# A change to a kernel

A Trainium2 kernel in Tile for eight cores. Each change is traced through the code before it is run; then its result is given, and at the end why.

## The inputs

From the reference program:

~~~python
kernel_name = 'mk_adaln_ffn_d1_seqx_r4_41576d'
~~~

The reference program's inputs, by name, type and shape, before any split over the cores:

~~~text
x: bfloat16 [2, 1024, 256]
cond_1024: bfloat16 [2, 256]
L0_cond_Wx: bfloat16 [256, 256]
L0_cond_Wh: bfloat16 [256, 256]
L0_cond_b: bfloat16 [256]
L0_ffn_shared_w1: bfloat16 [1024, 256]
L0_ffn_shared_w2: bfloat16 [256, 1024]
L0_ffn_experts_w1: bfloat16 [8, 1024, 256]
L0_ffn_experts_w2: bfloat16 [8, 256, 1024]
L0_ffn_gate_w: bfloat16 [8, 256]
~~~

## The kernel

This version passes the check below. Parts that the changes do not touch are left out, as marked.

~~~python
import contextlib
from concourse import mybir, bass
from concourse.masks import make_identity
from concourse.libnrt import PhysicalAddress, get_dma_mask_from_physical, logical_to_physical_core_id
ACT = mybir.ActivationFunctionType
ALU = mybir.AluOpType
BF = mybir.dt.bfloat16
HF = mybir.dt.float16
F32 = mybir.dt.float32
U32 = mybir.dt.uint32
I32 = mybir.dt.int32
AX = mybir.AxisListType
AXES = ("core_a", "core_b", "hbm")
L = 8
HL = L // 2
W = 15
NTOK = 256
NC = NTOK // L
NCH = NC + 1
HALO = 24
HC = HALO // L
CAPS = (176, 128, 96, 80, 80, 72, 56, 48)
GROUPS = ((0, 3), (1, 5, 6), (2, 4, 7))
GSIZE = [sum(CAPS[r] for r in g) for g in GROUPS]
GOFF = [256 * g for g in range(3)]
OFF = {r: GOFF[gi] + sum(CAPS[q] for q in g[:g.index(r)]) for gi, g in enumerate(GROUPS) for r in g}
WARM_RMS = 2.0 ** -9
NXC = HC + NC
def input_shard_spec():
    return {
        "L0_ffn_experts_w1": (AXES, None, None),
        "L0_ffn_experts_w2": (AXES, None, None),
        "L0_ffn_shared_w1": (AXES, None),
        "L0_ffn_shared_w2": (None, AXES),
    }
def kernel(tc, ins, outs):
# ... lines 37 to 39 left out
    G8 = [list(range(8))]
# ... lines 41 to 48 left out
        tc.manual_schedule(engines={mybir.EngineType.PE, mybir.EngineType.Activation, mybir.EngineType.DVE}),
    ):
        xn = cp.tile([128, 2, 256], BF, name="xn")
        xh = cp.tile([HALO, 256], BF, name="xh")
        wx = cp.tile([128, 2, 256], BF, name="wx")
        wh = cp.tile([128, 2, 256], BF, name="wh")
        cond = cp.tile([2, 256], BF, name="cond")
        auxw = cp.tile([128, 256], BF, name="auxw")
        gw = cp.tile([8, 256], BF, name="gw")
        w1n = [cp.tile([128, 4, 256], BF, name=f"w1n{i}") for i in range(2)]
        w2n = [cp.tile([128, 2, 512], BF, name=f"w2n{i}") for i in range(2)]
        s1n = cp.tile([128, 256], BF, name="s1n")
        s2n = cp.tile([128, 2, 128], BF, name="s2n")
        warm = cp.tile([128, 1], F32, name="warm")
        dz = cp.tile([128, 512], BF, name="dz")
# ... lines 64 to 80 left out
        ident = cp.tile([128, 128], BF, name="ident")
        make_identity(nc, ident[:])
        identH = cp.tile([128, 128], HF, name="identH")
        nc.gpsimd.tensor_copy(identH[:], ident[:])
        iota8 = cp.tile([128, 8], HF, name="iota8")
        nc.gpsimd.iota(iota8[:], [[1, 8]], base=0, channel_multiplier=0, allow_small_or_imprecise_dtypes=True)
        iotaS = cp.tile([128, 256], HF, name="iotaS")
        nc.gpsimd.iota(iotaS[:], [[1, 256]], base=-1024, channel_multiplier=0, allow_small_or_imprecise_dtypes=True)
        ones = cp.tile([128, 128], BF, name="ones")
        nc.gpsimd.memset(ones[:], 1.0)
        upper0 = cp.tile([128, 128], BF, name="upper0")
        nc.gpsimd.affine_select(out=upper0[:], in_=ones[:], compare_op=ALU.is_gt, fill=0.0, base=0, pattern=[[1, 128]], channel_multiplier=-1)
        upper = cp.tile([128, 128], BF, name="upper")
        nc.gpsimd.affine_select(out=upper[:], in_=upper0[:], compare_op=ALU.not_equal, fill=-1024.0, base=0, pattern=[[1, 128]], channel_multiplier=-1)
        tbl = cp.tile([128, 8], F32, name="tbl")
# ... lines 96 to 98 left out
        msk = cp.tile([128, 1], F32, name="msk")
        sel = cp.tile([2, 1], BF, name="sel")
        tbl2 = cp.tile([2, 8], F32, name="tbl2")
        nc.gpsimd.iota(tbl2[:], [[1, 8]], base=0, channel_multiplier=-4, allow_small_or_imprecise_dtypes=True)
        condT = cp.tile([128, 2], HF, name="condT")
        aux = cp.tile([128, 2, NXC, HL], BF, name="aux")
# ... lines 105 to 109 left out
        xT = cp.tile([128, 2, 2, NXC, HL], BF, name="xT")
        gwT = cp.tile([128, 2, 8], BF, name="gwT")
        H = cp.tile([128, 2, 2, NCH, HL], HF, name="H")
        hwarm = cp.tile([128, 2, NCH], HF, name="hwarm")
        ssend = cp.tile([128, 512], BF, name="ssend")
        wsend = cp.tile([128, 4, 1024], BF, name="wsend")
        srecv = cp.tile([128, 8, 512], BF, name="srecv")
        wrecv = [cp.tile([128, 8, 1024], BF, name=f"wrecv{j}") for j in range(4)]
        osend = cp.tile([128, 2, 256], BF, name="osend")
        orecv = [cp.tile([128, 7, 256], BF, name=f"orecv{n}") for n in range(2)]
        P = cp.tile([128, 2, 768], HF, name="P")
        nc.gpsimd.memset(P[:, :, 736:768], 0.0)
        slot_no = cp.tile([128, 6], F32, name="slot_no")
        nc.gpsimd.iota(slot_no[:], [[128, 6]], base=0, channel_multiplier=1, allow_small_or_imprecise_dtypes=True)
        owner = cp.tile([128, 6, 8], F32, name="owner")
        below = cp.tile([128, 6, 8], F32, name="below")
        caps = cp.tile([128, 8], F32, name="caps")
        for r in range(8):
            nc.gpsimd.memset(caps[:, r:r + 1], float(CAPS[r]))
            nc.gpsimd.tensor_scalar(below[:, :, r], slot_no[:], float(OFF[r] + CAPS[r]), None, op0=ALU.is_lt)
            nc.gpsimd.tensor_scalar(owner[:, :, r], slot_no[:], float(OFF[r]), None, op0=ALU.is_ge)
        nc.gpsimd.tensor_tensor(owner[:], owner[:], below[:], op=ALU.mult)
        iota16 = cp.tile([128, 8], F32, name="iota16")
        nc.gpsimd.iota(iota16[:], [[1, 8]], base=0, channel_multiplier=0, allow_small_or_imprecise_dtypes=True)
        nc.gpsimd.tensor_scalar(iota16[:], iota16[:], 1.0 / 16, None, op0=ALU.mult)
        for n in range(2):
            nc.gpsimd.memset(orecv[n][:], 0.0)
        dps = pmp.tile([128, 512], F32, name="dps", tag="pm")
        for i in range(7):
            nc.tensor.matmul(dps[:], lhsT=dz[:, 0:128], rhs=dz[:], start=True, stop=True)
        for n in range(2):
            px = p1p.tile([128, 2, 128], BF, name="pxt", tag="p1")
            for k in range(2):
                nc.tensor.transpose(px[:, k, :], xn[:, n, k * 128:(k + 1) * 128], ident[:])
            for k in range(2):
                (nc.vector.tensor_copy if n == 0 else nc.scalar.copy)(xT[:, k, :, HC + n * NC // 2:HC + (n + 1) * NC // 2, :], px[:, k, :].rearrange("p (c n l) -> p n c l", n=2, l=HL))
        px = p1p.tile([128, 2, 32], BF, name="pxh", tag="p1")
        for k in range(2):
            nc.tensor.transpose(px[:, k, 0:HALO], xh[:, k * 128:(k + 1) * 128], ident[0:HALO, 0:HALO])
        pc = pmp.tile([128, 512], F32, name="pc", tag="pm")
        for k in range(2):
            nc.tensor.matmul(pc[:, k:k + 1], lhsT=cond[:, k * 128:(k + 1) * 128], rhs=sel[:], start=True, stop=True)
        for k in range(2):
            nc.vector.tensor_scalar(xT[:, k, :, 0:HC, :], px[:, k, 0:HALO].rearrange("p (c n l) -> p n c l", n=2, l=HL), msk[:, 0:1], None, op0=ALU.mult)
        nc.vector.tensor_copy(condT[:], pc[:, 0:2])
        dps = pmp.tile([128, 512], F32, name="dps2", tag="pm")
        state = {}
        def job_shared():
            p = p1p.tile([128, 1024], BF, name="pts", tag="p1")
            for k in range(2):
                nc.tensor.transpose(p[:, k * 128:(k + 1) * 128], s1n[:, k * 128:(k + 1) * 128], ident[:])
            for k in range(2):
                nc.tensor.transpose(p[:, 256 + k * 128:256 + (k + 1) * 128], s2n[:, k, :], ident[:])
            nc.vector.tensor_copy(ssend[:], p[:, 0:512])
        def job_w(j, half):
            def f():
                if half == 0:
                    state[j] = p1p.tile([128, 1024], BF, name="ptw", tag="p1")
                    for k in range(2):
                        for i in range(2):
                            nc.tensor.transpose(state[j][:, k * 256 + i * 128:k * 256 + (i + 1) * 128], w1n[j // 2][:, 2 * (j % 2) + i, k * 128:(k + 1) * 128], ident[:])
                else:
                    p = state[j]
                    for i in range(2):
                        for k in range(2):
                            nc.tensor.transpose(p[:, 512 + i * 256 + k * 128:512 + i * 256 + (k + 1) * 128], w2n[j // 2][:, k, (2 * (j % 2) + i) * 128:(2 * (j % 2) + i + 1) * 128], ident[:])
                    nc.vector.tensor_copy(wsend[:, j, :], p[:])
            return f
        def job_gate():
            p = p1p.tile([128, 1024], BF, name="ptg", tag="p1")
            for k in range(2):
                nc.tensor.transpose(p[:, k * 8:(k + 1) * 8], gw[:, k * 128:(k + 1) * 128], ident[0:8, 0:8])
            nc.vector.tensor_copy(gwT[:], p[:, 0:16].rearrange("p (k e) -> p k e", k=2))
        m8 = cp.tile([128, 2, 8], F32, name="m8")
        ix = cp.tile([128, 2, 8], U32, name="ix")
        oh = cp.tile([128, 2, 2, 8], BF, name="oh")
        ohr = cp.tile([128, 2, 2, 8], BF, name="ohr")
        posb = cp.tile([128, 2, 8], F32, name="posb")
        cnt = cp.tile([128, 8], F32, name="cnt")
        csort = cp.tile([128, 8], F32, name="csort")
        cexp = cp.tile([128, 8], U32, name="cexp")
        htok = cp.tile([128, 2, 256], HF, name="htok")
        acts = cp.tile([128, 8, NC, 2, HL], BF, name="acts")
        def hsl(k, n):
            return H[:, k, n, 1:, :].rearrange("p c l -> p (c l)")
        def logits(n):
            p = p1p.tile([128, 8], F32, name="pl", tag="p1")
            for k in range(2):
                nc.tensor.matmul(p[:], lhsT=hsl(k, n), rhs=gwT[:, k, :], start=(k == 0), stop=(k == 1))
            nc.vector.max(m8[:, n, :], p[:])
            nc.vector.max_index(ix[:, n, :], m8[:, n, :], p[:])
            nc.vector.tensor_tensor(oh[:, n, :, :], iota8[:].unsqueeze(1).broadcast_to([128, 2, 8]), ix[:, n, 0:2].unsqueeze(2).broadcast_to([128, 2, 8]), op=ALU.is_equal)
        def tok(n):
            p = p1p.tile([128, 256], HF, name="pht", tag="p1")
            for k in range(2):
                nc.tensor.transpose(p[:, k * 128:(k + 1) * 128], hsl(k, n), identH[:])
            nc.scalar.copy(htok[:, n, :], p[:])
        def rank_experts():
            p = p1p.tile([128, 8], F32, name="pk", tag="p1")
            for n in range(2):
                for j in range(2):
                    nc.tensor.matmul(p[:], lhsT=ones[:], rhs=oh[:, n, j, :], start=(n == 0 and j == 0), stop=(n == 1 and j == 1))
            nc.vector.tensor_tensor(cnt[:], p[:], iota16[:], op=ALU.add)
            nc.vector.max(csort[:], cnt[:])
            nc.vector.max_index(cexp[:], csort[:], cnt[:])
            nc.vector.tensor_tensor(ohr[:], cexp[:].unsqueeze(1).unsqueeze(1).broadcast_to([128, 2, 2, 8]), ix[:, :, 0:2].unsqueeze(3).broadcast_to([128, 2, 2, 8]), op=ALU.is_equal)
        def slots():
            p = p1p.tile([128, 2, 8], F32, name="pp", tag="p1")
            for j in range(2):
                nc.tensor.matmul(p[:, 0, :], lhsT=upper[:], rhs=ohr[:, 0, j, :], start=(j == 0), stop=(j == 1), skip_group_check=True)
            for j in range(2):
                nc.tensor.matmul(p[:, 1, :], lhsT=ones[:], rhs=ohr[:, 0, j, :], start=False, stop=False, skip_group_check=True)
            for j in range(2):
                nc.tensor.matmul(p[:, 1, :], lhsT=upper[:], rhs=ohr[:, 1, j, :], start=False, stop=(j == 1), skip_group_check=True)
            nc.vector.tensor_copy(posb[:], p[:])
        def onehots(g):
            for n in range(2):
                for r in GROUPS[g]:
                    nc.vector.tensor_scalar(P[:, n, OFF[r]:OFF[r] + CAPS[r]], iotaS[:, 0:CAPS[r]], posb[:, n, r:r + 1], None, op0=ALU.is_equal)
        def shared1(n, i2, pool=p1p, tag="p1"):
            p = pool.tile([128, 2, 128], F32, name="ps", tag=tag)
            for i in range(2):
                for k in range(2):
                    nc.tensor.matmul(p[:, i, :], lhsT=srecv[:, 2 * i2 + i, k * 128:(k + 1) * 128], rhs=hsl(k, n), start=(k == 0), stop=(k == 1))
            nc.scalar.activation(acts[:, 2 * i2:2 * i2 + 2, :, n, :], p[:].rearrange("p i (c l) -> p i c l", l=HL), ACT.Silu)
        def gather_weights():
            with tc.collective(replica_groups=G8, shared_outs=[srecv[:]] + [w[:] for w in wrecv], sems=5) as cc:
                cc.remote_dma_broadcast_einops(srecv[:], ssend[:], remote_sem=cc.sems[4], repeat="R p f -> S p R f")
                for j in range(4):
                    cc.remote_dma_broadcast_einops(wrecv[j][:], wsend[:, j, :], remote_sem=cc.sems[j], repeat="R p f -> S p R f")
                cc.wait_inc(cc.sems[4], 16, acquire=[srecv[:]])
                for j in range(4):
                    cc.wait_inc(cc.sems[j], 16, acquire=[wrecv[j][:]])
        with tc.psum_pool(name="px", bufs=2) as pxp:
            groups = {}
            def bulk_parts(lo0, hi0, cuts):
                t = pxp.tile([128, 2, 512], F32, name="px")
                for st in range(lo0, hi0):
                    groups[st] = (t, st - lo0)
                parts = []
                for lo, hi in zip(cuts[:-1], cuts[1:]):
                    q = lo // L
                    n, a, b = lo % L // HL, lo % HL, lo % HL + hi - lo
                    for m in range(2):
                        def part(m=m, lo=lo, hi=hi, n=n, a=a, b=b):
                            o = t[:, m, (lo - lo0) * NCH:(hi - lo0) * NCH].rearrange("p (l c) -> p l c", c=NCH)
                            ms = slice(m * 128, (m + 1) * 128)
                            nc.tensor.matmul(o, lhsT=auxw[:, ms], rhs=aux[:, n, q:q + NCH, a:b].rearrange("p c l -> p l c"), start=(lo == lo0), stop=False, skip_group_check=True)
                            for k in range(2):
                                nc.tensor.matmul(o, lhsT=wx[:, k, ms], rhs=xT[:, k, n, q:q + NCH, a:b].rearrange("p c l -> p l c"), start=False, stop=(k == 1), skip_group_check=True)
                        parts.append(part)
                return parts
            fill = {}
            def add(s, f):
                fill.setdefault(s, []).append(f)
            def dummy(cols):
                def f():
                    nc.tensor.matmul(dps[:, 0:cols], lhsT=dz[:, 0:128], rhs=dz[:, 0:cols], start=True, stop=True)
                return f
# ... lines 269 to 279 left out
                add(9 + 2 * i, job_w(i + 1, 0))
                add(10 + 2 * i, job_w(i + 1, 1))
            add(15, job_gate)
            add(14, gather_weights)
            state["po"] = None
            def residual():
                state["po"] = po = pmp.tile([128, 2, 256], F32, name="po", tag="pm")
                for n in range(2):
                    nc.tensor.matmul(po[:, n, :], lhsT=ident[:], rhs=xn[:, n, :], start=(n == 0), stop=False, skip_group_check=True)
            for i in range(15, 20):
                add(i, dummy(256))
                add(i, dummy(128))
            add(19, residual)
            s0 = HALO - HL
            add(s0, lambda: logits(0))
            add(s0, lambda: tok(0))
            for i in range(4):
                add(s0 + i, lambda i=i: shared1(0, i))
            hprev = None
            for s in range(HALO - W - L, HALO):
                q, r = divmod(s, L)
# ... lines 301 to 312 left out
                if r == 0 and q < HC:
                    for m in range(2):
                        for k in range(2):
                            nc.tensor.matmul(t[:, m, col * NCH + HC - q:col * NCH + HC - q + 1], lhsT=wh[:, k, m * 128:(m + 1) * 128], rhs=condT[:, k:k + 1], start=False, stop=True, skip_group_check=True)
                if s >= HALO - L:
                    n, a = divmod(r, HL)
                    dst = H[:, :, n, :, a]
                    hprev = lambda k, n=n, a=a: H[:, k, n, :, a]
                else:
                    hn = hwarm if s == HALO - L - 1 else wp.tile([128, 2, NCH], HF, name="hn")
                    dst = hn[:]
                    hprev = lambda k, hn=hn: hn[:, k, :]
                nc.scalar.activation(dst, t[:, :, col * NCH:(col + 1) * NCH], ACT.Tanh)
                for f in fill.get(s, []):
                    f()
        po = state["po"]
        th = cp.tile([128, 2, 1], F32, name="th")
        def shared2(n):
            for h in range(8):
                nc.tensor.matmul(po[:, n, :], lhsT=acts[:, h, n * NC // 2:(n + 1) * NC // 2, :, :].rearrange("p c n l -> p (c n l)"), rhs=srecv[:, h, 256:512], start=False, stop=False, skip_group_check=True)
        with tc.psum_pool(name="pz", bufs=4, reuse_waits="tile") as pzp:
            logits(1)
            nc.vector.tensor_tensor(th[:], m8[:, :, 0:1], m8[:, :, 1:2], op=ALU.subtract)
            shared1(1, 0, pzp, "pz")
            tok(1)
            rank_experts()
            nc.scalar.activation(th[:], th[:], ACT.Tanh, scale=0.5)
            for i in range(1, 4):
                shared1(1, i, pzp, "pz")
            slots()
            shared2(0)
        dw = cp.tile([128, 2, NC], F32, name="dw")
        dq = cp.tile([128, 2, NC], BF, name="dq")
        nc.gpsimd.tensor_tensor(dw[:], H[:, :, 1, 0:NC, HL - 1], hwarm[:, :, 1:NCH], op=ALU.subtract)
        nc.gpsimd.tensor_tensor(dq[:], dw[:], dw[:], op=ALU.mult)
        ov = cp.tile([1, 8], F32, name="ov")
        osort = cp.tile([1, 8], F32, name="osort")
        osorti = cp.tile([1, 8], I32, name="osorti")
        oidx = cp.tile([1, 8], U32, name="oidx")
        wmax = cp.tile([1, 1], F32, name="wmax")
        fsend = cp.tile([1, 16], F32, name="fsend")
        frecv = cp.tile([1, 8, 16], F32, name="frecv")
        fsum = cp.tile([1, 1], F32, name="fsum")
        fail = cp.tile([1, 1], I32, name="fail")
        def checks():
            p = p1p.tile([128, NC], F32, name="pck", tag="p1")
# ... lines 359 to 361 left out
            nc.vector.max(osort[:], ov[:])
            nc.vector.max_index(oidx[:], osort[:], ov[:])
            nc.vector.tensor_copy(osorti[:], osort[:])
            nc.vector.tensor_reduce(out=wmax[:], in_=p[0:1, :], axis=AX.X, op=ALU.max)
            nc.vector.tensor_scalar(fsend[:], wmax[:].broadcast_to([1, 16]), 256.0 * WARM_RMS ** 2, None, op0=ALU.is_le)
            with tc.collective(replica_groups=G8, shared_outs=[frecv[:]], sems=1) as cc:
                cc.remote_dma_broadcast_einops(frecv[:], fsend[:], remote_sem=cc.sems[0], repeat="R p f -> S p R f")
                cc.wait_inc(cc.sems[0], 16, acquire=[frecv[:]])
        def check_result():
            nc.vector.tensor_reduce(out=fsum[:], in_=frecv[:, :, 0], axis=AX.X, op=ALU.add)
            nc.vector.tensor_scalar(fail[:], fsum[:], -1.0, 8.0, op0=ALU.mult, op1=ALU.add)
        with tc.psum_pool(name="py", bufs=1, reuse_waits="tile") as pyp:
            _, ranked = nc.values_load_multi_w_load_instructions(cexp[0:1, 0:8], engines=[mybir.EngineType.DVE, mybir.EngineType.Activation], min_val=0, max_val=7, skip_runtime_bounds_check_because="max_index over eight values returns 0 to 7")
            wr = {}
            def fetch(j, ranks, copy=nc.vector.tensor_copy):
                for r in ranks:
                    wr[j, r] = t = wrp.tile([128, 1024], BF, name="wr")
                    copy(t[:], wrecv[j][:, bass.ds(ranked[r], 1), :].rearrange("p e f -> p (e f)"))
            xe = cp.tile([128, 2, 768], HF, name="xe")
            pg = {}
            def gather(g):
                pg[g] = p = p1p.tile([128, 2, 256], F32, name="pg", tag="p1")
                for n in range(2):
                    for k in range(2):
                        nc.tensor.matmul(p[:, k, 0:GSIZE[g]], lhsT=htok[:, n, k * 128:(k + 1) * 128], rhs=P[:, n, GOFF[g]:GOFF[g] + GSIZE[g]], start=(n == 0 and k == 0), stop=(n == 1), skip_group_check=True)
            def packed(g, k, copy):
                copy(xe[:, k, GOFF[g]:GOFF[g] + GSIZE[g]], pg[g][:, k, 0:GSIZE[g]])
            g12 = cp.tile([128, 2, 2], F32, name="g12")
            gt1 = cp.tile([128, 2, 8], F32, name="gt1")
            gate = cp.tile([128, 2, 8], HF, name="gate")
            gsw = cp.tile([128, 6, 8], F32, name="gsw")
            gs = cp.tile([128, 6], F32, name="gs")
            G = cp.tile([128, 6, NC, 2, HL], HF, name="G")
            def gates():
                nc.vector.tensor_scalar(g12[:, :, 0:1], th[:], 0.5, 0.5, op0=ALU.mult, op1=ALU.add)
                nc.vector.tensor_scalar(g12[:, :, 1:2], th[:], -0.5, 0.5, op0=ALU.mult, op1=ALU.add)
                for n in range(2):
                    nc.vector.tensor_scalar(gt1[:, n, :], ohr[:, n, 0, :], g12[:, n, 0:1], None, op0=ALU.mult)
                    nc.vector.scalar_tensor_tensor(gate[:, n, :], ohr[:, n, 1, :], g12[:, n, 1:2], gt1[:, n, :], op0=ALU.mult, op1=ALU.add)
            def slot_gates():
                p = p1p.tile([128, 6, 8], F32, name="pgs", tag="p1")
                for t in range(6):
                    for n in range(2):
                        nc.tensor.matmul(p[:, t, :], lhsT=P[:, n, t * 128:(t + 1) * 128], rhs=gate[:, n, :], start=(t == 0 and n == 0), stop=(n == 1), skip_group_check=True)
                nc.vector.tensor_tensor(gsw[:], p[:], owner[:], op=ALU.mult)
                nc.vector.tensor_reduce(out=gs[:], in_=gsw[:], axis=AX.X, op=ALU.add)
            def slot_rows(t0, t1):
                p = p1p.tile([128, t1 - t0, 2, 128], HF, name="ppt", tag="p1")
                for t in range(t0, t1):
                    for n in range(2):
                        nc.tensor.transpose(p[:, t - t0, n, :], P[:, n, t * 128:(t + 1) * 128], identH[:])
                for n in range(2):
                    nc.scalar.copy(G[:, t0:t1, :, n, :], p[:, :, n, :].rearrange("p t (c l) -> p t c l", l=HL))
            posx = cp.tile([128, 2, 8], HF, name="posx")
            def overflow_ffn(op, rk):
                pe = op.tile([128, 2, 1], HF, name="pe")
                ge = op.tile([128, 2, 1], F32, name="ge")
                we = op.tile([128, 4, 1024], BF, name="we")
                P2 = op.tile([128, 2, 128], HF, name="P2")
                Pg2 = op.tile([128, 2, 128], HF, name="Pg2")
                xe2 = op.tile([128, 2, 128], HF, name="xe2")
                a2 = op.tile([128, 8, 128], BF, name="a2")
                yb2 = op.tile([128, 256], BF, name="yb2")
                G2 = op.tile([128, NC, 2, HL], HF, name="G2")
# ... lines 426 to 433 left out
                p = p1p.tile([128, 2, 128], F32, name="o1", tag="p1")
# ... lines 435 to 438 left out
                p = p1p.tile([128, 2, 128], HF, name="o2", tag="p1")
                for n in range(2):
                    nc.tensor.transpose(p[:, n, :], Pg2[:, n, :], identH[:])
                nc.vector.tensor_copy(G2[:].rearrange("p c n l -> p n c l"), p[:].rearrange("p n (c l) -> p n c l", l=HL))
                for j in range(4):
                    p = p1p.tile([128, 2, 128], F32, name="o3", tag="p1")
# ... lines 445 to 448 left out
                p = p1p.tile([128, 256], F32, name="o4", tag="p1")
                for h in range(8):
                    nc.tensor.matmul(p[:], lhsT=a2[:, h, :], rhs=we[:, h // 2, 512 + (h % 2) * 256:512 + (h % 2 + 1) * 256], start=(h == 0), stop=(h == 7))
                nc.vector.tensor_copy(yb2[:], p[:])
                for n in range(2):
                    nc.tensor.matmul(po[:, n, :], lhsT=G2[:, n * NC // 2:(n + 1) * NC // 2, :, :].rearrange("p c n l -> p (c n l)"), rhs=yb2[:], start=False, stop=False, skip_group_check=True)
            def overflow(i, op=None):
                excess = nc.values_load(osorti[0:1, i:i + 1], min_val=-256, max_val=NTOK)
                with contextlib.ExitStack() as st:
                    st.enter_context(tc.If(excess > 0))
                    if i == 0:
                        op = st.enter_context(tc.sbuf_pool(name="ov", bufs=1))
                        nc.vector.tensor_tensor(posx[:], posb[:], caps[:].unsqueeze(1).broadcast_to([128, 2, 8]), op=ALU.subtract)
                    if i < 2:
                        rk = nc.values_load(oidx[0:1, i:i + 1], engines=[mybir.EngineType.DVE], min_val=0, max_val=7)
                        overflow_ffn(op, rk)
                        overflow(i + 1, op)
                    else:
                        with tc.For_i(2, 4) as i2:
                            rk = nc.values_load(oidx[0:1, bass.ds(i2, 1)], engines=[mybir.EngineType.DVE], min_val=0, max_val=7)
                            overflow_ffn(op, rk)
            y = [pyp.tile([128, 2, 256], F32, name=f"y{g}") for g in range(3)]
            yT = cp.tile([128, 3, 2, 256], BF, name="yT")
            yb = cp.tile([128, 6, 256], BF, name="yb")
            def w1(j, g):
                p = p1p.tile([128, 2, 256], F32, name="pw", tag="p1")
                first = True
                for r in GROUPS[g]:
                    o = OFF[r] - GOFF[g]
                    for i in range(2):
                        for k in range(2):
                            nc.tensor.matmul(p[:, i, o:o + CAPS[r]], lhsT=wr[j, r][:, k * 256 + i * 128:k * 256 + (i + 1) * 128], rhs=xe[:, k, OFF[r]:OFF[r] + CAPS[r]], start=first, stop=(k == 1), skip_group_check=True)
                            first = False
                a = wp.tile([128, 2, 256], BF, name="a")
                nc.scalar.activation(a[:, :, 0:GSIZE[g]], p[:, :, 0:GSIZE[g]], ACT.Silu)
                return a
            def w2(j, g, a):
                first = j == 0
                for r in GROUPS[g]:
                    o = OFF[r] - GOFF[g]
                    for i in range(2):
                        for m in range(2):
                            nc.tensor.matmul(y[g][:, m, o:o + CAPS[r]], lhsT=wr[j, r][:, 512 + i * 256 + m * 128:512 + i * 256 + (m + 1) * 128], rhs=a[:, i, o:o + CAPS[r]], start=first, stop=(j == 3 and i == 1), skip_group_check=True)
                            first = False
                if j == 3:
                    nc.vector.tensor_copy(yT[:, g, 0, 0:GSIZE[g]], y[g][:, 0, 0:GSIZE[g]])
                    nc.scalar.copy(yT[:, g, 1, 0:GSIZE[g]], y[g][:, 1, 0:GSIZE[g]])
            def rows(t):
                return min(128, GSIZE[t // 2] - 128 * (t % 2))
            def back(g):
                p = p1p.tile([128, 2, 256], BF, name="pb", tag="p1")
                for t in (2 * g, 2 * g + 1):
                    u = 128 * (t % 2)
                    for m in range(2):
                        nc.tensor.transpose(p[0:rows(t), t % 2, m * 128:(m + 1) * 128], yT[:, g, m, u:u + rows(t)], ident[:])
                for t in (2 * g, 2 * g + 1):
                    n = rows(t)
                    if t % 2 == 0:
                        nc.vector.tensor_scalar(yb[0:n, t, :], p[0:n, t % 2, :], gs[0:n, t:t + 1], None, op0=ALU.mult)
                    else:
                        nc.scalar.activation(yb[0:n, t, :], p[0:n, t % 2, :], ACT.Copy, scale=gs[0:n, t:t + 1])
            def combine(g, n):
                for t in (2 * g, 2 * g + 1):
                    q = rows(t)
                    nc.tensor.matmul(po[:, n, :], lhsT=G[0:q, t, n * NC // 2:(n + 1) * NC // 2, :, :].rearrange("p c n l -> p (c n l)"), rhs=yb[0:q, t, :], start=False, stop=(t == 5), skip_group_check=True)
            dve, act = nc.vector.tensor_copy, nc.scalar.copy
            fetch(0, (0,), act)
            onehots(0)
            gather(0)
            onehots(1)
            packed(0, 0, dve)
            packed(0, 1, act)
            fetch(0, (3,), act)
            shared2(1)
            gather(1)
            onehots(2)
            packed(1, 0, dve)
            packed(1, 1, act)
            fetch(0, (1, 5, 6), dve)
            a = {}
            a[0, 0] = w1(0, 0)
            gather(2)
            packed(2, 0, dve)
            packed(2, 1, act)
            fetch(0, (2, 4, 7), dve)
            a[0, 1] = w1(0, 1)
            w2(0, 0, a[0, 0])
            gates()
            fetch(1, (0, 3), dve)
            fetch(1, (1,), act)
            a[0, 2] = w1(0, 2)
            w2(0, 1, a[0, 1])
# ... lines 541 to 557 left out
            w2(2, 0, a[2, 0])
            fetch(3, (0, 3, 1, 5, 6, 2, 4, 7), dve)
            a[2, 2] = w1(2, 2)
            w2(2, 1, a[2, 1])
# ... lines 562 to 569 left out
            w2(3, 2, a[3, 2])
            back(1)
            combine(0, 0)
            combine(0, 1)
            back(2)
            combine(1, 0)
            combine(1, 1)
            overflow(0)
            combine(2, 0)
            nc.scalar.copy(osend[:, 0, :], po[:, 0, :])
            combine(2, 1)
            nc.scalar.copy(osend[:, 1, :], po[:, 1, :])
        failed = nc.values_load(fail[0:1, 0:1], min_val=0, max_val=8)
        with tc.collective(replica_groups=G8, shared_outs=[orecv[0][:], orecv[1][:]], sems=2) as cc:
            for arm in tc.SwitchCoreId([mybir.EngineType.Pool]):
                rank = arm.logical % 8
                base = arm.logical - rank
                phys = [logical_to_physical_core_id(base + r, arm.node_id_4) for r in range(8)]
                if rank == 0:
                    cc.wait_entry_barrier(synchronizes=[orecv[0][:], orecv[1][:]])
                    for n in range(2):
                        total = sum(bin(get_dma_mask_from_physical(phys[r], phys[0])).count("1") for r in range(1, 8))
                        cc.wait_inc(cc.sems[n], total, acquire=[orecv[n][:]])
                else:
                    dst = PhysicalAddress.from_phys(phys[0], node_id=arm.node_id_4)
                    for n in range(2):
                        cc.remote_dma(
                            orecv[n][:, rank - 1, :],
                            osend[:, n, :],
# ... lines 599 to 607 left out
        with tc.If(failed > 0):
# ... lines 609 to 612 left out
            ):
                xall = fp.tile([128, 2, 2, 1024], BF, name="xall")
                hall = fp.tile([128, 2, 2, 1024], HF, name="hall")
                hst = fp.tile([128, 2, 2], HF, name="hst")
                p = p1p.tile([128, 2, 2], F32, name="f0", tag="p1")
# ... lines 618 to 621 left out
                with tc.For_i(0, 2048, 128) as t0:
                    xt = fwp.tile([128, 256], BF, name="xt")
                    nc.sync.dma_start(out=xt[:], in_=x[bass.ds(t0, 128), :])
                    p = p1p.tile([128, 2, 128], BF, name="f1", tag="p1")
# ... lines 626 to 628 left out
                with tc.For_i(0, 1024, 8) as t0:
                    xc = fwp.tile([128, 2, 2, 8], BF, name="xc")
                    hc = fwp.tile([128, 2, 2, 8], HF, name="hc")
                    for k in range(2):
                        nc.vector.tensor_copy(xc[:, k, :, :], xall[:, k, :, bass.ds(t0, 8)])
                    for u in range(8):
                        p = p1p.tile([128, 2, 2], F32, name="f2", tag="p1")
# ... lines 636 to 647 left out
                with tc.For_i(0, 2048, 256) as t0:
                    hb = fwp.tile([128, 2, 256], HF, name="hb")
                    nc.vector.tensor_copy(hb[:], hflat[:, :, bass.ds(t0, 256)])
                    xb = fwp.tile([128, 2, 256], BF, name="xb")
                    nc.sync.dma_start(out=xb[:], in_=x[bass.ds(t0, 256), :].rearrange("(n p) d -> p n d", p=128))
                    fl = fwp.tile([128, 2, 8], F32, name="fl")
                    fm = fwp.tile([128, 2, 8], F32, name="fm")
                    fi = fwp.tile([128, 2, 8], U32, name="fi")
                    fo = fwp.tile([128, 2, 2, 8], BF, name="fo")
                    fg = fwp.tile([128, 2, 8], F32, name="fg")
                    ft = fwp.tile([128, 2, 1], F32, name="ft")
                    f12 = fwp.tile([128, 2, 2], F32, name="f12")
                    for n in range(2):
                        p = p1p.tile([128, 8], F32, name="f3", tag="p1")
# ... lines 662 to 674 left out
                    acc = fwp.tile([128, 2, 256], F32, name="acc")
                    def ffn(w1, w2t):
                        fy = fyp.tile([128, 2, 256], F32, name="fy")
                        for h in range(8):
                            p = p1p.tile([128, 256], F32, name="f4", tag="p1")
                            for k in range(2):
                                nc.tensor.matmul(p[:], lhsT=w1(h, k), rhs=hb[:, k, :], start=(k == 0), stop=(k == 1))
                            fa = fwp.tile([128, 256], BF, name="fa")
                            nc.scalar.activation(fa[:], p[:], ACT.Silu)
                            for n in range(2):
                                nc.tensor.matmul(fy[:, n, :], lhsT=fa[:, n * 128:(n + 1) * 128], rhs=w2t(h), start=(h == 0 and n == 0), stop=(h == 7), skip_group_check=True)
                        return fy
                    fy = ffn(lambda h, k: srecv[:, h, k * 128:(k + 1) * 128], lambda h: srecv[:, h, 256:512])
                    nc.vector.tensor_tensor(acc[:], fy[:], xb[:], op=ALU.add)
                    with tc.For_i(0, 8) as e:
                        fe = fp.tile([128, 4, 1024], BF, name="fe")
                        ge = fwp.tile([128, 2, 1], F32, name="fge")
# ... lines 692 to 700 left out
                    ob = fwp.tile([128, 2, 256], BF, name="ob")
# ... lines 702 to 704 left out
~~~

## The check

Each version is built for the chip and then run in the instruction-level simulator with its race detector on. The run must end, and the outputs must be finite and agree with the reference within bounds. A version can fail by a data race, a semaphore race, a deadlock, NaN or inf, wrong values, a read of memory that it has not written, or a refusal by the build. The simulator fills memory that was never written with NaN and refuses most reads of bytes that still belong to an earlier tile. Tile gives a tile its slot at its first write; tiles of one tag take their slots in the order in which the code first writes them, while other ready work may be reordered; a deadlock over slots is found when the kernel is built.

## Change 1, to the kernel above

~~~diff
--- before.py
+++ after.py
@@ -132,11 +132,10 @@
         iota16 = cp.tile([128, 8], F32, name="iota16")
         nc.gpsimd.iota(iota16[:], [[1, 8]], base=0, channel_multiplier=0, allow_small_or_imprecise_dtypes=True)
         nc.gpsimd.tensor_scalar(iota16[:], iota16[:], 1.0 / 16, None, op0=ALU.mult)
-        for n in range(2):
-            nc.gpsimd.memset(orecv[n][:], 0.0)
         dps = pmp.tile([128, 512], F32, name="dps", tag="pm")
-        for i in range(7):
+        for i in range(6):
             nc.tensor.matmul(dps[:], lhsT=dz[:, 0:128], rhs=dz[:], start=True, stop=True)
+        nc.tensor.matmul(dps[:, 0:256], lhsT=dz[:, 0:128], rhs=dz[:, 0:256], start=True, stop=True)
         for n in range(2):
             px = p1p.tile([128, 2, 128], BF, name="pxt", tag="p1")
             for k in range(2):
@@ -209,6 +208,8 @@
             for n in range(2):
                 for j in range(2):
                     nc.tensor.matmul(p[:], lhsT=ones[:], rhs=oh[:, n, j, :], start=(n == 0 and j == 0), stop=(n == 1 and j == 1))
+                if n == 0:
+                    shared1(1, 1, state["pz"], "pz")
             nc.vector.tensor_tensor(cnt[:], p[:], iota16[:], op=ALU.add)
             nc.vector.max(csort[:], cnt[:])
             nc.vector.max_index(cexp[:], csort[:], cnt[:])
@@ -222,24 +223,30 @@
             for j in range(2):
                 nc.tensor.matmul(p[:, 1, :], lhsT=upper[:], rhs=ohr[:, 1, j, :], start=False, stop=(j == 1), skip_group_check=True)
             nc.vector.tensor_copy(posb[:], p[:])
-        def onehots(g):
+        def onehots(g, eng=nc.vector):
             for n in range(2):
                 for r in GROUPS[g]:
-                    nc.vector.tensor_scalar(P[:, n, OFF[r]:OFF[r] + CAPS[r]], iotaS[:, 0:CAPS[r]], posb[:, n, r:r + 1], None, op0=ALU.is_equal)
+                    eng.tensor_scalar(P[:, n, OFF[r]:OFF[r] + CAPS[r]], iotaS[:, 0:CAPS[r]], posb[:, n, r:r + 1], None, op0=ALU.is_equal)
         def shared1(n, i2, pool=p1p, tag="p1"):
             p = pool.tile([128, 2, 128], F32, name="ps", tag=tag)
             for i in range(2):
                 for k in range(2):
                     nc.tensor.matmul(p[:, i, :], lhsT=srecv[:, 2 * i2 + i, k * 128:(k + 1) * 128], rhs=hsl(k, n), start=(k == 0), stop=(k == 1))
             nc.scalar.activation(acts[:, 2 * i2:2 * i2 + 2, :, n, :], p[:].rearrange("p i (c l) -> p i c l", l=HL), ACT.Silu)
-        def gather_weights():
-            with tc.collective(replica_groups=G8, shared_outs=[srecv[:]] + [w[:] for w in wrecv], sems=5) as cc:
-                cc.remote_dma_broadcast_einops(srecv[:], ssend[:], remote_sem=cc.sems[4], repeat="R p f -> S p R f")
-                for j in range(4):
-                    cc.remote_dma_broadcast_einops(wrecv[j][:], wsend[:, j, :], remote_sem=cc.sems[j], repeat="R p f -> S p R f")
-                cc.wait_inc(cc.sems[4], 16, acquire=[srecv[:]])
-                for j in range(4):
-                    cc.wait_inc(cc.sems[j], 16, acquire=[wrecv[j][:]])
+        weights = contextlib.ExitStack()
+        po = {}
+        def send_weights():
+            state["cc"] = cc = weights.enter_context(tc.collective(replica_groups=G8, shared_outs=[srecv[:]] + [w[:] for w in wrecv], sems=5))
+            cc.remote_dma_broadcast_einops(srecv[:], ssend[:], remote_sem=cc.sems[4], repeat="R p f -> S p R f")
+            for j in range(4):
+                cc.remote_dma_broadcast_einops(wrecv[j][:], wsend[:, j, :], remote_sem=cc.sems[j], repeat="R p f -> S p R f")
+            cc.wait_inc(cc.sems[4], 16, acquire=[srecv[:]])
+            for j in range(2):
+                cc.wait_inc(cc.sems[j], 16, acquire=[wrecv[j][:]])
+        def await_weights():
+            for j in range(2, 4):
+                state["cc"].wait_inc(state["cc"].sems[j], 16, acquire=[wrecv[j][:]])
+            weights.close()
         with tc.psum_pool(name="px", bufs=2) as pxp:
             groups = {}
             def bulk_parts(lo0, hi0, cuts):
@@ -280,16 +287,16 @@
                 add(9 + 2 * i, job_w(i + 1, 0))
                 add(10 + 2 * i, job_w(i + 1, 1))
             add(15, job_gate)
-            add(14, gather_weights)
-            state["po"] = None
-            def residual():
-                state["po"] = po = pmp.tile([128, 2, 256], F32, name="po", tag="pm")
-                for n in range(2):
-                    nc.tensor.matmul(po[:, n, :], lhsT=ident[:], rhs=xn[:, n, :], start=(n == 0), stop=False, skip_group_check=True)
+            add(14, send_weights)
+            for n in range(2):
+                add(4 + n, lambda n=n: nc.vector.memset(orecv[n][:], 0.0))
+            def residual(n, pool, tag):
+                po[n] = pool.tile([128, 256], F32, name=f"po{n}", tag=tag)
+                nc.tensor.matmul(po[n][:], lhsT=ident[:], rhs=xn[:, n, :], start=True, stop=False, skip_group_check=True)
             for i in range(15, 20):
                 add(i, dummy(256))
                 add(i, dummy(128))
-            add(19, residual)
+            add(19, lambda: residual(0, pmp, "pm"))
             s0 = HALO - HL
             add(s0, lambda: logits(0))
             add(s0, lambda: tok(0))
@@ -325,22 +332,28 @@
                 nc.scalar.activation(dst, t[:, :, col * NCH:(col + 1) * NCH], ACT.Tanh)
                 for f in fill.get(s, []):
                     f()
-        po = state["po"]
         th = cp.tile([128, 2, 1], F32, name="th")
-        def shared2(n):
-            for h in range(8):
-                nc.tensor.matmul(po[:, n, :], lhsT=acts[:, h, n * NC // 2:(n + 1) * NC // 2, :, :].rearrange("p c n l -> p (c n l)"), rhs=srecv[:, h, 256:512], start=False, stop=False, skip_group_check=True)
+        g12 = cp.tile([128, 2, 2], F32, name="g12")
+        gt1 = cp.tile([128, 2, 8], F32, name="gt1")
+        gate = cp.tile([128, 2, 8], HF, name="gate")
+        def shared2(n, h0, h1):
+            for h in range(h0, h1):
+                nc.tensor.matmul(po[n][:], lhsT=acts[:, h, n * NC // 2:(n + 1) * NC // 2, :, :].rearrange("p c n l -> p (c n l)"), rhs=srecv[:, h, 256:512], start=False, stop=False, skip_group_check=True)
         with tc.psum_pool(name="pz", bufs=4, reuse_waits="tile") as pzp:
+            state["pz"] = pzp
             logits(1)
             nc.vector.tensor_tensor(th[:], m8[:, :, 0:1], m8[:, :, 1:2], op=ALU.subtract)
             shared1(1, 0, pzp, "pz")
             tok(1)
             rank_experts()
             nc.scalar.activation(th[:], th[:], ACT.Tanh, scale=0.5)
-            for i in range(1, 4):
+            for i in range(2, 4):
                 shared1(1, i, pzp, "pz")
+            shared2(0, 0, 4)
+            nc.vector.tensor_scalar(g12[:, :, 0:1], th[:], 0.5, 0.5, op0=ALU.mult, op1=ALU.add)
+            nc.vector.tensor_scalar(g12[:, :, 1:2], th[:], -0.5, 0.5, op0=ALU.mult, op1=ALU.add)
             slots()
-            shared2(0)
+            shared2(0, 4, 8)
         dw = cp.tile([128, 2, NC], F32, name="dw")
         dq = cp.tile([128, 2, NC], BF, name="dq")
         nc.gpsimd.tensor_tensor(dw[:], H[:, :, 1, 0:NC, HL - 1], hwarm[:, :, 1:NCH], op=ALU.subtract)
@@ -371,12 +384,15 @@
             nc.vector.tensor_reduce(out=fsum[:], in_=frecv[:, :, 0], axis=AX.X, op=ALU.add)
             nc.vector.tensor_scalar(fail[:], fsum[:], -1.0, 8.0, op0=ALU.mult, op1=ALU.add)
         with tc.psum_pool(name="py", bufs=1, reuse_waits="tile") as pyp:
-            _, ranked = nc.values_load_multi_w_load_instructions(cexp[0:1, 0:8], engines=[mybir.EngineType.DVE, mybir.EngineType.Activation], min_val=0, max_val=7, skip_runtime_bounds_check_because="max_index over eight values returns 0 to 7")
+            ranked = {}
+            def load_ranks(eng, copy):
+                _, ranked[copy] = nc.values_load_multi_w_load_instructions(cexp[0:1, 0:8], engines=[eng], min_val=0, max_val=7, skip_runtime_bounds_check_because="max_index over eight values returns 0 to 7")
             wr = {}
-            def fetch(j, ranks, copy=nc.vector.tensor_copy):
+            dve, act = nc.vector.tensor_copy, nc.scalar.copy
+            def fetch(j, ranks, copy):
                 for r in ranks:
                     wr[j, r] = t = wrp.tile([128, 1024], BF, name="wr")
-                    copy(t[:], wrecv[j][:, bass.ds(ranked[r], 1), :].rearrange("p e f -> p (e f)"))
+                    copy(t[:], wrecv[j][:, bass.ds(ranked[copy][r], 1), :].rearrange("p e f -> p (e f)"))
             xe = cp.tile([128, 2, 768], HF, name="xe")
             pg = {}
             def gather(g):
@@ -386,15 +402,10 @@
                         nc.tensor.matmul(p[:, k, 0:GSIZE[g]], lhsT=htok[:, n, k * 128:(k + 1) * 128], rhs=P[:, n, GOFF[g]:GOFF[g] + GSIZE[g]], start=(n == 0 and k == 0), stop=(n == 1), skip_group_check=True)
             def packed(g, k, copy):
                 copy(xe[:, k, GOFF[g]:GOFF[g] + GSIZE[g]], pg[g][:, k, 0:GSIZE[g]])
-            g12 = cp.tile([128, 2, 2], F32, name="g12")
-            gt1 = cp.tile([128, 2, 8], F32, name="gt1")
-            gate = cp.tile([128, 2, 8], HF, name="gate")
             gsw = cp.tile([128, 6, 8], F32, name="gsw")
             gs = cp.tile([128, 6], F32, name="gs")
             G = cp.tile([128, 6, NC, 2, HL], HF, name="G")
             def gates():
-                nc.vector.tensor_scalar(g12[:, :, 0:1], th[:], 0.5, 0.5, op0=ALU.mult, op1=ALU.add)
-                nc.vector.tensor_scalar(g12[:, :, 1:2], th[:], -0.5, 0.5, op0=ALU.mult, op1=ALU.add)
                 for n in range(2):
                     nc.vector.tensor_scalar(gt1[:, n, :], ohr[:, n, 0, :], g12[:, n, 0:1], None, op0=ALU.mult)
                     nc.vector.scalar_tensor_tensor(gate[:, n, :], ohr[:, n, 1, :], g12[:, n, 1:2], gt1[:, n, :], op0=ALU.mult, op1=ALU.add)
@@ -451,7 +462,7 @@
                     nc.tensor.matmul(p[:], lhsT=a2[:, h, :], rhs=we[:, h // 2, 512 + (h % 2) * 256:512 + (h % 2 + 1) * 256], start=(h == 0), stop=(h == 7))
                 nc.vector.tensor_copy(yb2[:], p[:])
                 for n in range(2):
-                    nc.tensor.matmul(po[:, n, :], lhsT=G2[:, n * NC // 2:(n + 1) * NC // 2, :, :].rearrange("p c n l -> p (c n l)"), rhs=yb2[:], start=False, stop=False, skip_group_check=True)
+                    nc.tensor.matmul(po[n][:], lhsT=G2[:, n * NC // 2:(n + 1) * NC // 2, :, :].rearrange("p c n l -> p (c n l)"), rhs=yb2[:], start=False, stop=False, skip_group_check=True)
             def overflow(i, op=None):
                 excess = nc.values_load(osorti[0:1, i:i + 1], min_val=-256, max_val=NTOK)
                 with contextlib.ExitStack() as st:
@@ -491,37 +502,36 @@
                             nc.tensor.matmul(y[g][:, m, o:o + CAPS[r]], lhsT=wr[j, r][:, 512 + i * 256 + m * 128:512 + i * 256 + (m + 1) * 128], rhs=a[:, i, o:o + CAPS[r]], start=first, stop=(j == 3 and i == 1), skip_group_check=True)
                             first = False
                 if j == 3:
-                    nc.vector.tensor_copy(yT[:, g, 0, 0:GSIZE[g]], y[g][:, 0, 0:GSIZE[g]])
-                    nc.scalar.copy(yT[:, g, 1, 0:GSIZE[g]], y[g][:, 1, 0:GSIZE[g]])
+                    (act if g == 2 else dve)(yT[:, g, :, 0:GSIZE[g]], y[g][:, :, 0:GSIZE[g]])
             def rows(t):
                 return min(128, GSIZE[t // 2] - 128 * (t % 2))
             def back(g):
-                p = p1p.tile([128, 2, 256], BF, name="pb", tag="p1")
                 for t in (2 * g, 2 * g + 1):
-                    u = 128 * (t % 2)
+                    p = p1p.tile([128, 256], BF, name="pb", tag="p1")
+                    n, u = rows(t), 128 * (t % 2)
                     for m in range(2):
-                        nc.tensor.transpose(p[0:rows(t), t % 2, m * 128:(m + 1) * 128], yT[:, g, m, u:u + rows(t)], ident[:])
-                for t in (2 * g, 2 * g + 1):
-                    n = rows(t)
-                    if t % 2 == 0:
-                        nc.vector.tensor_scalar(yb[0:n, t, :], p[0:n, t % 2, :], gs[0:n, t:t + 1], None, op0=ALU.mult)
+                        nc.tensor.transpose(p[0:n, m * 128:(m + 1) * 128], yT[:, g, m, u:u + n], ident[:])
+                    if t % 2:
+                        nc.vector.tensor_scalar(yb[0:n, t, :], p[0:n, :], gs[0:n, t:t + 1], None, op0=ALU.mult)
                     else:
-                        nc.scalar.activation(yb[0:n, t, :], p[0:n, t % 2, :], ACT.Copy, scale=gs[0:n, t:t + 1])
+                        nc.scalar.activation(yb[0:n, t, :], p[0:n, :], ACT.Copy, scale=gs[0:n, t:t + 1])
             def combine(g, n):
                 for t in (2 * g, 2 * g + 1):
                     q = rows(t)
-                    nc.tensor.matmul(po[:, n, :], lhsT=G[0:q, t, n * NC // 2:(n + 1) * NC // 2, :, :].rearrange("p c n l -> p (c n l)"), rhs=yb[0:q, t, :], start=False, stop=(t == 5), skip_group_check=True)
-            dve, act = nc.vector.tensor_copy, nc.scalar.copy
-            fetch(0, (0,), act)
+                    nc.tensor.matmul(po[n][:], lhsT=G[0:q, t, n * NC // 2:(n + 1) * NC // 2, :, :].rearrange("p c n l -> p (c n l)"), rhs=yb[0:q, t, :], start=False, stop=(t == 5), skip_group_check=True)
+            residual(1, pyp, "po1")
+            shared2(1, 0, 8)
+            onehots(2, nc.gpsimd)
+            await_weights()
+            load_ranks(mybir.EngineType.Activation, act)
+            fetch(0, (0, 3), act)
             onehots(0)
             gather(0)
+            load_ranks(mybir.EngineType.DVE, dve)
             onehots(1)
             packed(0, 0, dve)
             packed(0, 1, act)
-            fetch(0, (3,), act)
-            shared2(1)
             gather(1)
-            onehots(2)
             packed(1, 0, dve)
             packed(1, 1, act)
             fetch(0, (1, 5, 6), dve)
@@ -570,15 +580,14 @@
             w2(3, 2, a[3, 2])
             back(1)
             combine(0, 0)
-            combine(0, 1)
             back(2)
             combine(1, 0)
-            combine(1, 1)
             overflow(0)
             combine(2, 0)
-            nc.scalar.copy(osend[:, 0, :], po[:, 0, :])
-            combine(2, 1)
-            nc.scalar.copy(osend[:, 1, :], po[:, 1, :])
+            nc.scalar.copy(osend[:, 0, :], po[0][:])
+            for g in range(3):
+                combine(g, 1)
+            nc.vector.tensor_copy(osend[:, 1, :], po[1][:])
         failed = nc.values_load(fail[0:1, 0:1], min_val=0, max_val=8)
         with tc.collective(replica_groups=G8, shared_outs=[orecv[0][:], orecv[1][:]], sems=2) as cc:
             for arm in tc.SwitchCoreId([mybir.EngineType.Pool]):
~~~

### Trace

1. The hunks in order.
 - The Pool memsets of `orecv` go, and the seventh warm-up matmul narrows to 256 columns of `dps`.
 - `rank_experts` calls `shared1(1, 1, state["pz"], "pz")` inside its accumulation.
 - `onehots` takes an engine.
 - `gather_weights` splits into `send_weights` (waits on sems 4, 0, 1) and `await_weights` (2, 3, then close).
 - `orecv` memsets move to DVE at fills 4 and 5. `residual` writes one `po[n]` tile: n=0 in tag "pm", n=1 in pool `py`, tag "po1".
 - `g12`, `gt1`, `gate` are declared earlier, and the `g12` writes move before `slots`. `shared2` takes an h range.
 - `ranked` becomes a dict keyed by copy function, loaded once per engine.
 - `w2` evacuates both halves of `y[g]` in one copy; `back` uses one "p1" tile per t; the `combine` calls are reordered and `osend[:, 1]` is copied by DVE.

2. Warm-up and `orecv`. `dps[:, 0:256]` with `start=True` is a scratch write with matching shapes. The step loop is `range(HALO - W - L, HALO)` = 1..23, so `fill.get(4)` and `fill.get(5)` do run, once each. The lambdas bind `n=n`. A DVE memset of SBUF bf16 is legal. Can a remote row arrive before the zeroes? `tc.collective(replica_groups=G8, shared_outs=[orecv[0][:], orecv[1][:]], sems=2)` still names both tiles, and the memsets precede it in code, so the tracked dependency simply moves from Pool to DVE.

3. `rank_experts`. PE order is ones×oh[0,0] (start), ones×oh[0,1], four `shared1` matmuls, ones×oh[1,0], ones×oh[1,1] (stop). Does a `start` in `shared1` clear the open sum? The Trainium skill's PSUM page says a first matmul clears bits over its own 2 KiB bank and quadrants. `p` of the count is a "p1" tile and `ps` is a "pz" tile; live tiles have separate banks, so the count's bits survive. `state["pz"] = pzp` is set before the call, and `shared1` is bound by then. Tag "pz" sees i2 = 0, 1, 2, 3: four tiles for `bufs=4`. No slot has to be reused.

4. `shared2(0, 0, 4)` ahead of `slots`. It reads `acts[:, h, 0:16, :, :]`, whose fourth axis spans both n, so h=0..3 need `shared1(0,0..1)` and `shared1(1,0..1)`. Those are traced at fills 16 and 17, before `rank_experts`, and inside it. The second call, h=4..7, needs i2=2,3 for both n; those for n=1 are issued by the `range(2, 4)` loop before either half. Eight h values are added once each. In `slots` the bank's single start remains first, and the interposed `po[0]` matmuls are in another bank.

5. `po` banks. Old: one bank, `start=(n == 0)`, the second half relying on cleared bits. New: `po[0]` and `po[1]` are [128,256] F32, 1 KiB padded to a bank, each with its own `start=True` over 256 columns. Every later matmul (8 from shared2, 6 from combine, any from overflow) uses `start=False`. `residual(1, ...)` precedes `shared2(1, 0, 8)`, `overflow(0)` and the combines, so the first write to `po[1]` is the start.

6. Bank total. `px` holds two tiles of 2×512 F32 = 4 KiB, thus 4 banks, beside "p1" and "pm" in the old code; so those two take at most 4. `pz` takes 4. `py` now has y0, y1, y2 of 2 KiB plus po1: 4 banks, after `pz` closes. That is 8 at most. The reuse of a `pz` bank by `po[1]` depends on the Silu that reads the old tile; PE's start comes after tracked release, and that Silu is earlier in ACT's code order.

7. The gates. `th` is written by ACT Tanh after `shared1(1,1)`; DVE's two `g12` writes follow in code, columns 0 and 1. `gates()` later reads `ohr` and `g12`, all written. Could DVE waiting on ACT stall a cycle? ACT's Tanh needs the DVE subtraction, which comes earlier, and nothing later. The wait is forward only.

8. Open collective. At fill 14 `job_w(3, 1)` was added before `send_weights`, so `wsend[:, 3]` is complete for the send. `srecv`, `wrecv[0]`, `wrecv[1]` are acquired there. `shared1` at step 16 reads `srecv` after sem 4's wait; the fetches with j=0 and 1 read after sems 0 and 1. `await_weights` acquires `wrecv[2]`, `wrecv[3]` ahead of the first fetch in the final sequence. Each sem has one broadcast and one wait of 16, so no second increment stream can meet a wait. The context spans the exit of `px` and the life of `pz`; how the builder regards that is not shown, and no line makes it conflict.

9. `onehots(2, nc.gpsimd)`. Ranks 2, 4, 7: 96+80+48 = 224, columns 512..735; the memset tail is 736..767. Operands are SBUF `P`, `iotaS`, and the [128,1] F32 scalar `posb`: no PSUM touches Pool. Same-engine comparisons with `tensor_scalar` already run there for `below`. `gather(2)` on PE reads these columns after a tracked cross-engine dependency, and `slot_gates` and `slot_rows` likewise. Concurrent DVE writes go to columns 0..511. The SBUF page's shared port costs only time. No race is found here.

10. Ranks. `load_ranks(Activation, act)` precedes `fetch(0, (0, 3), act)`; `load_ranks(DVE, dve)` precedes `fetch(0, (1, 5, 6), dve)`. The same `act` and `dve` objects are key and argument, so lookup succeeds, and each copy uses its own engine's registers. The "wr" first writes stay 0, 3, 1, 5, 6, 2, 4, 7. Calls in the left-out lines 541 to 557 cannot be checked for the now-required `copy`; the visible calls all pass it.

11. Output end. `yT[:, g, :, 0:GSIZE]` and `y[g][:, :, 0:GSIZE]` are both [128,2,256] (224 for g=2), PSUM to SBUF on ACT or DVE. In `back`, for t=0 rows=128, t=3 rows=128, t=5 rows=96: output `p[0:96, 0:256]`, scalar `gs[0:96, 5:6]`. Each p1 tile is evacuated before the next is written in code; DVE and ACT orders agree, so a reused slot waits only on earlier reads. `combine(g, 1)` for g=0..2 covers t=0..5, with the last stop at 5, then DVE reads `po[1]`. `po[0]` gets t=0..5 before ACT reads it. Separate banks keep ACT's read clear of PE's `po[1]` matmuls, and overflow adds land before both copies.

12. Weighing. No visible line gives a certain or possible race, stale read or misplaced start. The riskiest new access is the reading of `srecv` while the collective is still open; `cc.wait_inc(cc.sems[4], 16, acquire=[srecv[:]])` closes it. Residual doubt lies in the non-nested context and unseen lines. The forecast is that it passes.

Verdict before the run: it passes the check (chance of passing: 79 in 100).

### Result

The version passed the check.

## Why change 1 passed

A near version read memory that it had not written, or went out of bounds:

~~~text
concourse.bass_interp.WorkerFailure: Worker process crashed during simulation: 1 (exit code 1), 2 (exit code 1), 3 (exit code 1), 5 (exit code 1), 6 (exit code 1), 7 (exit code 1), 8 (exit code 1)
Worker 1 raised RuntimeError: Attempt to read data for sbuf tensor acts_267 (id: 63) accessed memory that's partially uninitialized
(The other workers' errors are in this exception's `raised`, and on stderr.)
~~~

From that version to this one:

~~~diff
--- before.py
+++ after.py
@@ -210,5 +210,5 @@
                     nc.tensor.matmul(p[:], lhsT=ones[:], rhs=oh[:, n, j, :], start=(n == 0 and j == 0), stop=(n == 1 and j == 1))
                 if n == 0:
-                    shared2(0, 0, 3)
+                    shared1(1, 1, state["pz"], "pz")
             nc.vector.tensor_tensor(cnt[:], p[:], iota16[:], op=ALU.add)
             nc.vector.max(csort[:], cnt[:])
@@ -341,4 +341,5 @@
                 nc.tensor.matmul(po[n][:], lhsT=acts[:, h, n * NC // 2:(n + 1) * NC // 2, :, :].rearrange("p c n l -> p (c n l)"), rhs=srecv[:, h, 256:512], start=False, stop=False, skip_group_check=True)
         with tc.psum_pool(name="pz", bufs=4, reuse_waits="tile") as pzp:
+            state["pz"] = pzp
             logits(1)
             nc.vector.tensor_tensor(th[:], m8[:, :, 0:1], m8[:, :, 1:2], op=ALU.subtract)
@@ -347,11 +348,11 @@
             rank_experts()
             nc.scalar.activation(th[:], th[:], ACT.Tanh, scale=0.5)
-            for i in range(1, 4):
+            for i in range(2, 4):
                 shared1(1, i, pzp, "pz")
-            shared2(0, 3, 5)
+            shared2(0, 0, 4)
             nc.vector.tensor_scalar(g12[:, :, 0:1], th[:], 0.5, 0.5, op0=ALU.mult, op1=ALU.add)
             nc.vector.tensor_scalar(g12[:, :, 1:2], th[:], -0.5, 0.5, op0=ALU.mult, op1=ALU.add)
             slots()
-            shared2(0, 5, 8)
+            shared2(0, 4, 8)
         dw = cp.tile([128, 2, NC], F32, name="dw")
         dq = cp.tile([128, 2, NC], BF, name="dq")
~~~

The easiest place to break is the read of `acts` by `shared2(0, ...)`. Its operand `acts[:, h, n * NC // 2:(n + 1) * NC // 2, :, :]` keeps the whole fourth axis. So even for n=0 each h needs both token halves, written by `shared1(0, i)` and `shared1(1, i)` with i = h // 2.

The near version called `shared2(0, 0, 3)` inside `rank_experts`, when only `shared1(1, 0, pzp, "pz")` had run for the second half. That covers h=0 and 1. For h=2 the first half was written by `shared1(0, 1)`, but the second was due only in the later `range(1, 4)` loop. Of the 16·2·4 = 128 columns read, 64 had no writer yet. That fits the message: `acts_267` "partially uninitialized". The message names no instruction, but by the printed code h=2 is the only read of `acts` in the lines that differ that lacks a writer.

This version puts `shared1(1, 1, state["pz"], "pz")` at that place, and `shared2(0, 0, 4)` follows `rank_experts()`. All of h=0..3 then have both halves. The loop `range(2, 4)` writes the second half of h=4..7 before `shared2(0, 4, 8)`. The deciding rule, that a version can fail by a read of memory that it has not written, comes from the check and the message.

On a chip. No chip run of this version is shown, and a pass in the simulator leaves that open.

The trace in hindsight. The forecast was right. Step 4 decided it: it saw that the operand spans both n and matched each range of h with its `shared1` calls. Two step numbers are false. Step 4 says "fills 16 and 17", but `s0 = HALO - HL` is 24 − 4 = 20, so `shared1(0, 0)` and `shared1(0, 1)` run at 20 and 21. Step 8 says "`shared1` at step 16"; it is step 20. The order claimed survives both corrections. Step 10 rested on the left-out fetch calls, and step 8 on a left-out loop header for `job_w`. The pass settles, for the simulator, the open doubts about the collective spanning two pools and about `copy` being required.

To carry over. When an accumulation over h is split and moved earlier, list for each h every writer of the full slice it reads, including axes the slice does not narrow, and check that all of them come earlier in the code.
